# A change to a kernel

A Trainium2 kernel in Tile. Each change is traced through the code before it is run; then its result is given, and at the end why.

## The reference

~~~python
import numpy as np
import jax
import jax.numpy as jnp
def _softmax(x, axis=-1):
    return jax.nn.softmax(x, axis=axis)
def _gelu(x):
    return jax.nn.gelu(x, approximate=True)
def _silu(x):
    return jax.nn.silu(x)
def _sigmoid(x):
    return jax.nn.sigmoid(x)
def _layernorm(x, axis=-1, eps=1e-5):
    m = jnp.mean(x, axis=axis, keepdims=True)
    v = jnp.var(x, axis=axis, keepdims=True)
    return (x - m) / jnp.sqrt(v + eps)
def _scatter_add(tgt, idx, src, axis=0):
    return tgt.at[idx].add(src)
def _segment_sum(src, seg, n):
    return jax.ops.segment_sum(src, seg, n)
kernel_name = 'mk_adj_preln_d2_adj_512_650f68'
def setup_inputs(seed: int = 0):
    np.random.seed(seed)
    _w = jnp.asarray
    def _rec_inputs():
        import jax
        import jax.numpy as jnp
        _gk = jax.random.key(seed)
        x = -0.0005207 + 1.001 * jax.random.normal(jax.random.fold_in(_gk, 1), (2708, 512), jnp.float32)
        _w = (1.0 + jnp.arange(2708, dtype=jnp.float32)) ** -0.5
        _w = _w / _w.mean()
        _pij = jnp.clip(0.00590842 * _w[:, None] * _w[None, :], 0.0, 1.0)
        _a = jax.random.uniform(jax.random.fold_in(_gk, 2), (2708, 2708)) < _pij
        _af = _a.astype(jnp.float32)
        adj = _af
        return x, adj
    x, adj = _rec_inputs()
    def _L0_gnn_setup():
        import jax, jax.numpy as jnp
        import numpy as np
        NEG_INF = -10000000000.0
        LEAKY_ALPHA = 0.2
        key = jax.random.key(seed)
        k1, k2, k3, k4, k5 = jax.random.split(key, 5)
        N, F, H, D = (4096, 512, 8, 64)
        X = jax.random.normal(k1, (N, F), dtype=jnp.float32)
        A = jax.random.randint(k2, (N, N), 0, 2).astype(jnp.float32)
        W = jax.random.normal(k3, (H, F, D), dtype=jnp.float32) * (1.0 / np.sqrt(F))
        b = jnp.zeros((H, D), dtype=jnp.float32)
        a_self = jax.random.normal(k4, (H, D), dtype=jnp.float32) * (1.0 / np.sqrt(D))
        a_neigh = jax.random.normal(k5, (H, D), dtype=jnp.float32) * (1.0 / np.sqrt(D))
        return {'X': X, 'A': A, 'W': W, 'b': b, 'a_self': a_self, 'a_neigh': a_neigh}
    _L0_gnn_all = _L0_gnn_setup()
    _L0_gnn_in = {k: v for k, v in _L0_gnn_all.items() if k in ('W', 'b', 'a_self', 'a_neigh', )}
    del _L0_gnn_all
    def _L1_gnn_setup():
        import jax, jax.numpy as jnp
        import numpy as np
        N, D_IN, D_ATTN, STEPS, P_NUC, TAU = (4096, 512, 64, 2, 0.9, 1.0)
        LN_EPS = 1e-05
        def _xavier(key, shape):
            fan_in, fan_out = (shape[-2], shape[-1])
            lim = np.sqrt(6.0 / (fan_in + fan_out))
            return jax.random.uniform(key, shape, jnp.float32, -lim, lim)
        def _adj_from_feats(Xa, W1, W2, W3):
            Q = Xa @ W1
            K = Xa @ W3
            logits = Q @ W2 @ K.T / TAU
            idx = jnp.argsort(-logits, axis=1)
            vals = jnp.take_along_axis(logits, idx, axis=1)
            csum = jnp.cumsum(jax.nn.softmax(vals, axis=1), axis=1)
            k_i = jnp.sum(csum < P_NUC, axis=1) + 1
            ranks = jnp.arange(logits.shape[1])[None, :]
            keep_sorted = ranks < k_i[:, None]
            inv = jnp.argsort(idx, axis=1)
            keep = jnp.take_along_axis(keep_sorted, inv, axis=1)
            masked = jnp.where(keep, logits, -jnp.inf)
            return jax.nn.softmax(masked, axis=1)
        key = jax.random.key(seed)
        ks = jax.random.split(key, 9)
        return {'X': jax.random.normal(ks[0], (N, D_IN), jnp.float32), 'S': jax.random.uniform(ks[1], (N, N), jnp.float32), 'W1': _xavier(ks[2], (D_IN, D_ATTN)), 'W2': _xavier(ks[3], (D_ATTN, D_ATTN)), 'W3': _xavier(ks[4], (D_IN, D_ATTN)), 'U1': _xavier(ks[5], (STEPS, D_IN, D_IN)), 'U2': _xavier(ks[6], (STEPS, D_IN, D_IN)), 'U3': _xavier(ks[7], (STEPS, D_IN, D_IN)), 'gamma': jnp.ones((D_IN,), jnp.float32), 'beta': jnp.zeros((D_IN,), jnp.float32)}
    _L1_gnn_all = _L1_gnn_setup()
    _L1_gnn_in = {k: v for k, v in _L1_gnn_all.items() if k in ('W1', 'W2', 'W3', 'U1', 'U2', 'U3', 'gamma', 'beta', )}
    del _L1_gnn_all
    return {
        "x": x,
        "adj": adj,
        "L0_gnn_W": _L0_gnn_in["W"],
        "L0_gnn_b": _L0_gnn_in["b"],
        "L0_gnn_a_self": _L0_gnn_in["a_self"],
        "L0_gnn_a_neigh": _L0_gnn_in["a_neigh"],
        "L1_gnn_W1": _L1_gnn_in["W1"],
        "L1_gnn_W2": _L1_gnn_in["W2"],
        "L1_gnn_W3": _L1_gnn_in["W3"],
        "L1_gnn_U1": _L1_gnn_in["U1"],
        "L1_gnn_U2": _L1_gnn_in["U2"],
        "L1_gnn_U3": _L1_gnn_in["U3"],
        "L1_gnn_gamma": _L1_gnn_in["gamma"],
        "L1_gnn_beta": _L1_gnn_in["beta"],
    }
def reference(x, adj, L0_gnn_W, L0_gnn_b, L0_gnn_a_self, L0_gnn_a_neigh, L1_gnn_W1, L1_gnn_W2, L1_gnn_W3, L1_gnn_U1, L1_gnn_U2, L1_gnn_U3, L1_gnn_gamma, L1_gnn_beta):
    import jax
    import jax.numpy as jnp
    def _L0_gnn_ref(X, A, W, b, a_self, a_neigh):
        import jax, jax.numpy as jnp
        import numpy as np
        NEG_INF = -10000000000.0
        LEAKY_ALPHA = 0.2
        feats = jnp.einsum('nf,hfd->hnd', X, W)
        e_self = jnp.einsum('hnd,hd->hn', feats, a_self)
        e_neigh = jnp.einsum('hnd,hd->hn', feats, a_neigh)
        dense = e_self[:, :, None] + e_neigh[:, None, :]
        dense = jnp.where(dense >= 0, dense, LEAKY_ALPHA * dense)
        mask = NEG_INF * (1.0 - A)
        dense = dense + mask[None, :, :]
        attn = jax.nn.softmax(dense, axis=-1)
        out = jnp.einsum('hnm,hmd->hnd', attn, feats) + b[:, None, :]
        H, N, D = out.shape
        out = jnp.transpose(out, (1, 0, 2)).reshape(N, H * D)
        return jax.nn.relu(out)
    def _L1_gnn_ref(X, S, W1, W2, W3, U1, U2, U3, gamma, beta):
        import jax, jax.numpy as jnp
        import numpy as np
        N, D_IN, D_ATTN, STEPS, P_NUC, TAU = (4096, 512, 64, 2, 0.9, 1.0)
        LN_EPS = 1e-05
        def _xavier(key, shape):
            fan_in, fan_out = (shape[-2], shape[-1])
            lim = np.sqrt(6.0 / (fan_in + fan_out))
            return jax.random.uniform(key, shape, jnp.float32, -lim, lim)
        def _adj_from_feats(Xa, W1, W2, W3):
            Q = Xa @ W1
            K = Xa @ W3
            logits = Q @ W2 @ K.T / TAU
            idx = jnp.argsort(-logits, axis=1)
            vals = jnp.take_along_axis(logits, idx, axis=1)
            csum = jnp.cumsum(jax.nn.softmax(vals, axis=1), axis=1)
            k_i = jnp.sum(csum < P_NUC, axis=1) + 1
            ranks = jnp.arange(logits.shape[1])[None, :]
            keep_sorted = ranks < k_i[:, None]
            inv = jnp.argsort(idx, axis=1)
            keep = jnp.take_along_axis(keep_sorted, inv, axis=1)
            masked = jnp.where(keep, logits, -jnp.inf)
            return jax.nn.softmax(masked, axis=1)
        n = X.shape[0]
        S = S + jnp.eye(n, dtype=X.dtype)
        Rf = S / jnp.clip(S.sum(axis=1, keepdims=True), 1e-12)
        Rb = S / jnp.clip(S.sum(axis=0), 1e-12)[:, None]
        Xf, Xb, Xa = (X, X, X)
        Z = jnp.zeros_like(X)
        for s in range(STEPS):
            A = _adj_from_feats(Xa, W1, W2, W3)
            Xf = Rf @ Xf
            Xb = Rb @ Xb
            Xa = A @ Xa
            Z = Z + (Xf @ U1[s] + Xb @ U2[s] + Xa @ U3[s])
        Y = X + Z
        mu = Y.mean(axis=-1, keepdims=True)
        var = Y.var(axis=-1, keepdims=True)
        return (Y - mu) / jnp.sqrt(var + LN_EPS) * gamma + beta
    h = jnp.maximum(_layernorm(x, axis=-1), 0.0)
    x = x + _L0_gnn_ref(h, adj, L0_gnn_W, L0_gnn_b, L0_gnn_a_self, L0_gnn_a_neigh)
    h = jnp.maximum(_layernorm(x, axis=-1), 0.0)
    x = x + _L1_gnn_ref(h, adj, L1_gnn_W1, L1_gnn_W2, L1_gnn_W3, L1_gnn_U1, L1_gnn_U2, L1_gnn_U3, L1_gnn_gamma, L1_gnn_beta)
    return x
~~~

## The kernel

This version passes the check below. Parts that the changes do not touch are left out, as marked.

~~~python
import math
from contextlib import ExitStack
import concourse.bass as bass
import concourse.tile as tile
from concourse import mybir
from concourse.masks import make_identity
from concourse._compat import with_exitstack
F32 = mybir.dt.float32
BF16 = mybir.dt.bfloat16
I32 = mybir.dt.int32
U8 = mybir.dt.uint8
F32R = mybir.dt.float32r
AF = mybir.ActivationFunctionType
OP = mybir.AluOpType
AX = mybir.AxisListType
PSUM = bass.MemoryType.PSUM
DRAM = bass.MemoryType.DRAM
PE = mybir.EngineType.PE
ACT = mybir.EngineType.Activation
DVE = mybir.EngineType.DVE
SP = mybir.EngineType.SP
P = 128
LEAKY_ALPHA = 0.2
LN_EPS = 1e-5
P_NUC = 0.9
X_LO = math.exp(-4.0)
X_HI = 1.003
BISECT_STEPS = 28
GUESS = ((0.715, -0.82, 0.4), (0.711, -0.798, 0.392))
ABOUT = (0.88, 1.0, 1.12)
CURVE = 0.4
CAP = 0.06
AIM = (4.0, 8.0)
ROUNDS = (2, 4)
MORE_ROUNDS = 3
NEXT = (8, 16)
TINY = 2.0 ** -80
ROUND = 1.5 * 2.0 ** 23
# ... lines 39 to 58 left out
):
    nc = tc.nc
    N, D = x.shape
    H, _, DH = w_gat.shape
    DA = w1.shape[1]
    STEPS = u1.shape[0]
    assert D == H * DH == 512 and STEPS == 2 and DA == 64
    KD = D // P
    NT = -(-N // P)
    rows = [min(P, N - i * P) for i in range(NT)]
    cols = [slice(i * P, i * P + rows[i]) for i in range(NT)]
    NFULL = N // P
    NCH = -(-N // 512)
    CW = -(-(-(-N // NCH)) // 4) * 4
    chunks = [(c, min(c + CW, N)) for c in range(0, N, CW)]
    TG = 4
    tgroups = [list(range(g, min(g + TG, NT))) for g in range(0, NT, TG)]
    G = 2
    pairs = [list(range(g, min(g + G, NT))) for g in range(0, NT, G)]
    quads = [list(range(g, min(g + 2 * G, NT))) for g in range(0, NT, 2 * G)]
    dram = ctx.enter_context(tc.tile_pool(name="dram", bufs=1, space=DRAM))
    const = ctx.enter_context(tc.tile_pool(name="const", bufs=1))
    xb_d = dram.tile([N, D], F32, name="xb_d")
    va_d = dram.tile([N, D], F32, name="va_d")
    y_d = dram.tile([N, D], F32, name="y_d")
    kq_d = [dram.tile([P, 2, NT * P], F32, name=f"kq_d{s}") for s in range(STEPS)]
    s_d = dram.tile([NT * P, NT * P], F32, name="s_d")
    vhl_d = dram.tile([NT * P, 2, D], F32, name="vhl_d")
    fhl_d = dram.tile([NT * P, 2, D], F32, name="fhl_d")
    bhl_d = dram.tile([NT * P, 2, D], F32, name="bhl_d")
    tt_d = [dram.tile([P, KD, 2 * G * P], F32, name=f"tt_d{i}") for i in range(len(quads))]
    xa_d = dram.tile([N, D], F32, name="xa_d")
    en_d = dram.tile([H, N], F32, name="en_d")
    rank_d = dram.tile([NT * P], BF16, name="rank_d")
    ident = const.tile([P, P], F32, name="ident")
    make_identity(nc, ident)
    nhalf = const.tile([P, 1], F32, name="nhalf")
    nc.vector.memset(nhalf, -0.5)
    rsum = const.tile([P, NT], F32, name="rsum")
    csum = const.tile([P, NT], F32, name="csum")
    rinv = const.tile([P, NT], F32, name="rinv")
    cinv = const.tile([P, NT], F32, name="cinv")
    ratio = const.tile([P, NT], F32, name="ratio")
    def row_bcast(ap, n):
        return bass.AP(tensor=ap.tensor, offset=ap.offset, ap=[[0, P], [1, n]])
    def moments(pool, src, pr):
        st = pool.tile([P, 6], F32, name="ln_st")
        mv = pool.tile([P, 2], F32, name="ln_mv")
        rs = pool.tile([P, 1], F32, name="ln_rs")
        nc.vector.bn_stats(st[:pr], src)
        nc.vector.bn_aggr(mv[:pr], st[:pr])
        nc.gpsimd.tensor_scalar(rs[:pr], mv[:pr, 1:2], LN_EPS, None, op0=OP.add)
        nc.gpsimd.tensor_tensor(rs[:pr], rs[:pr], nhalf[:pr], OP.pow)
        return mv[:pr, 0:1], rs[:pr]
    def transposed(pool, psum, src, pr, name):
        pt = psum.tile([P, KD, P], F32, name="t")
        for k in range(KD):
            nc.tensor.transpose(pt[:, k, :pr], src[:pr, k * P:(k + 1) * P], ident[:pr, :pr])
        dst = pool.tile([P, KD, P], F32, name=name)
        nc.scalar.copy(dst[:, :, :pr], pt[:, :, :pr])
        return dst
    kw = const.tile([P, KD, 2 * DA], F32, name="kw")
    def project(pool, pk, v_t, t, s, bufs=None):
        pr = rows[t]
        for k in range(KD):
            nc.tensor.matmul(pk[:, :pr], lhsT=kw[:, k, :], rhs=v_t[:, k, :pr], start=(k == 0), stop=(k == KD - 1))
        big = pool.tile([P, P], F32, name="kq_b", bufs=bufs)
        hl = pool.tile([P, 2, P], F32, name="kq_hl", bufs=bufs)
# ... lines 127 to 135 left out
    def split_rows(pool, eng, x, t, to):
        pr = rows[t]
        hl = pool.tile([P, 2, D], F32, name="split_hl")
        if pr < P:
            nc.gpsimd.memset(hl, 0.0)
        nc.vector.tensor_scalar(hl[:pr, 0].bitcast(I32), x.bitcast(I32), -4096, None, op0=OP.bitwise_and)
        eng.tensor_tensor(hl[:pr, 1], x, hl[:pr, 0], op=OP.subtract)
        nc.gpsimd.dma_start(out=to[t * P:(t + 1) * P], in_=hl)
    C = 1.0 - LEAKY_ALPHA
    DV = DH + 1
    HG = 4
    hgroups = [list(range(g, min(g + HG, H))) for g in range(0, H, HG)]
    NB = -(-NT // TG)
# ... lines 149 to 152 left out
    with ExitStack() as l0:
        big = l0.enter_context(tc.tile_pool(name="l0", bufs=1))
        fw = big.tile([P, NT, H, DV], F32, name="fw")
        kk = big.tile([P, NT, H], F32, name="kk")
        b_b = big.tile([P, D], F32, name="b_b")
        fsum = big.tile([P, D], F32, name="fsum")
        lone = big.tile([P, NT], F32, name="lone")
        lone_n = big.tile([P, NT], F32, name="lone_n")
        cpart = big.tile([P, NT, len(tchunks)], F32, name="cpart")
        nc.sync.dma_start(out=b_b, in_=row_bcast(b_gat, D))
        beta_b = big.tile([P, D], F32, name="beta_b")
        nc.sync.dma_start(out=beta_b, in_=row_bcast(beta, D))
        with tc.tile_pool(name="l0w", bufs=1) as wp, tc.tile_pool(name="l0p", bufs=2) as pp, \
                tc.tile_pool(name="l0ps", bufs=2, space=PSUM) as ps:
            def cleared(t):
                pr = rows[t]
                xt = pp.tile([P, D], F32, name="xt", bufs=3)
                nc.sync.dma_start(out=xt[:pr], in_=x[cols[t], :])
                h = pp.tile([P, D], F32, name="h", bufs=3)
                mean, rs = moments(pp, xt[:pr], pr)
                nc.vector.tensor_scalar(h[:pr], xt[:pr], mean, rs, op0=OP.subtract, op1=OP.mult)
                nc.gpsimd.tensor_scalar(h[:pr], h[:pr], 0.0, None, op0=OP.max)
                return h
            hts = [cleared(t) for t in range(min(2, NT))]
            w_sb = wp.tile([P, KD, D], F32, name="w_sb")
# ... lines 178 to 182 left out
            wa = wp.tile([P, KD, 2 * H], F32, name="wa")
            for i, vec in enumerate((a_self, a_neigh)):
                v_b = pp.tile([P, D], F32, name="v_b")
                nc.sync.dma_start(out=v_b, in_=row_bcast(vec, D))
                for k in range(KD):
                    prod = pp.tile([P, D], F32, name="prod")
# ... lines 189 to 193 left out
            w1_sb = wp.tile([P, KD, DA], F32, name="w1_sb")
            w2_sb = wp.tile([DA, DA], F32, name="w2_sb")
            w1_t = wp.tile([DA, KD, P], F32, name="w1_t")
            nc.sync.dma_start(out=w1_sb, in_=w1.rearrange("(k p) a -> p k a", p=P))
            nc.sync.dma_start(out=w2_sb, in_=w2)
            pw_t = ps.tile([P, KD, P], F32, name="tp")[:DA]
# ... lines 200 to 202 left out
            pw = ps.tile([P, D], F32, name="pf")[:, :KD * DA].rearrange("p (k a) -> p k a", k=KD)
# ... lines 204 to 206 left out
            hs = wp.tile([P, KD, NT], F32, name="hs")
            for t in range(NT):
                pr = rows[t]
                h = hts[t]
                pt = ps.tile([P, KD, P], F32, name="tp")
                h_t = pp.tile([P, KD, P], F32, name="h_t")
# ... lines 213 to 219 left out
                pf = ps.tile([P, D], F32, name="pf")
                pe = ps.tile([P, 2 * H], F32, name="pe")
# ... lines 222 to 229 left out
                if t % TG == 0:
                    es = pp.tile([P, TG, H], F32, name="es")
# ... lines 232 to 234 left out
                if t % TG == TG - 1 or t == NT - 1:
                    pr_t = ps.tile([TG * H, P], F32, name="pr_t")
                    nc.tensor.transpose(pr_t, es.rearrange("p t h -> p (t h)"), ident)
                    r_t = pp.tile([TG * H, P], F32, name="r_t")
# ... lines 239 to 245 left out
            hsum = wp.tile([P, KD], F32, name="hsum")
            nc.vector.tensor_reduce(hsum, hs, axis=AX.X, op=OP.add)
            psum_f = ps.tile([P, D], F32, name="pf")
            for k in range(KD):
                hsum_b = pp.tile([P, P], F32, name="hsum_b")
# ... lines 251 to 254 left out
        adjp = l0.enter_context(tc.tile_pool(name="l0adj", bufs=2))
        rbp = l0.enter_context(tc.tile_pool(name="l0r", bufs=2))
        tp = l0.enter_context(tc.tile_pool(name="l0t", bufs=10))
        work = l0.enter_context(tc.tile_pool(name="l0work", bufs=2))
        small = l0.enter_context(tc.tile_pool(name="l0small", bufs=3))
        halves = l0.enter_context(tc.tile_pool(name="l0halves", bufs=1))
        ps_o = l0.enter_context(tc.tile_pool(name="l0pso", bufs=6, space=PSUM))
        ps_t = l0.enter_context(tc.tile_pool(name="l0pst", bufs=1, space=PSUM))
        def row_sums(t):
            pr = rows[t]
            arow = adjp.tile([P, N], F32, name="arow", bufs=1)
            nc.sync.dma_start(out=arow[:pr], in_=adj[cols[t], :])
            nc.scalar.activation(arow[:pr], arow[:pr], AF.Copy, accum_out=rsum[:pr, t:t + 1])
            nc.gpsimd.tensor_scalar(lone[:pr, t:t + 1], rsum[:pr, t:t + 1], 0.0, None, op0=OP.is_equal)
            nc.gpsimd.tensor_scalar(lone_n[:pr, t:t + 1], lone[:pr, t:t + 1], float(N), None, op0=OP.mult)
        def shares(grp, n0, cw):
            r_b = rbp.tile([P, HG, 512], F32, name="r_b")
            nc.sync.dma_start(
                out=r_b[:, :len(grp), :cw],
                in_=bass.AP(tensor=en_d.tensor, offset=en_d.offset + grp[0] * N + n0,
                            ap=[[0, P], [N, len(grp)], [1, cw]]))
            return r_b
        def finished(t, o_t, c0, bank, final):
# ... lines 278 to 280 left out
            def turned():
                xt = work.tile([P, D], F32, name="xt0", bufs=3)
                nc.sync.dma_start(out=xt[:pr], in_=x[cols[t], :])
                held.append(xt)
                for g, grp in enumerate(hgroups):
                    pn = bank(g)
                    pns.append(pn[:, :HG * DV].rearrange("p (h d) -> p h d", h=HG))
                    for i, hd in enumerate(grp):
                        nc.tensor.transpose(pns[g][:pr, i, :], o_t[:, hd, c0:c0 + pr], ident[:DV, :DV])
            def shared():
                den = small.tile([P, H], F32, name="den")
                rden = small.tile([P, H], F32, name="rden")
                o = work.tile([P, D], F32, name="o", bufs=3)
# ... lines 294 to 306 left out
            def normed():
                xt, o = held
                nc.vector.scalar_tensor_tensor(o[:pr], o[:pr], 0.0, xt[:pr], op0=OP.max, op1=OP.add)
                if final:
                    nc.vector.tensor_copy(xt[:pr], o[:pr])
                held.extend(moments(small, o[:pr], pr))
                if not final:
                    with_beta(o)
            def with_beta(o):
                xt = held[0]
                nc.gpsimd.tensor_add(xt[:pr], o[:pr], beta_b[:pr])
                nc.gpsimd.dma_start(out=xb_d[cols[t], :], in_=xt[:pr])
            def cleared():
                _, o, mean, rs = held
                v = work.tile([P, D], F32, name="v", bufs=3)
                held.append(v)
                nc.vector.tensor_scalar(o[:pr], o[:pr], mean, rs, op0=OP.subtract, op1=OP.mult)
                nc.scalar.activation(v[:pr], o[:pr], AF.Relu)
                nc.gpsimd.dma_start(out=va_d[cols[t], :], in_=v[:pr])
            def asked():
                v = held[4]
                pt = bank(0).rearrange("p (k d) -> p k d", k=KD)
                for k in range(KD):
                    nc.tensor.transpose(pt[:, k, :pr], v[:pr, k * P:(k + 1) * P], ident[:pr, :pr])
                v_t = work.tile([P, KD, P], F32, name="v_t", bufs=2)
                nc.scalar.copy(v_t[:, :, :pr], pt[:, :, :pr])
                if not final:
                    split_rows(halves, nc.gpsimd, v[:pr], t, vhl_d)
                project(halves, bank(1), v_t, t, 0, bufs=TG)
            def rest():
                split_rows(halves, nc.vector, held[4][:pr], t, vhl_d)
                with_beta(held[0])
            return [turned, shared, normed, cleared, asked] + [rest] * final
        later = {}
        for ci, tiles in enumerate(tchunks):
# ... lines 342 to 345 left out
            for t in range(NT):
                pr = rows[t]
                a_c.append(adjp.tile([P, 512], F32, name="a_c", bufs=NT + 2))
                nc.sync.dma_start(out=a_c[t][:pr, :cw], in_=adj_t[cols[t], n0:n1])
                s_c = small.tile([P, 512], F32R, name="s_c", bufs=4)
# ... lines 351 to 362 left out
            o_t = work.tile([DV, H, 512], F32, name="o_t", bufs=1)
            for grp, r_b in zip(hgroups, r_bs):
                po = [ps_o.tile([P, 512], F32, name="po")[:DV] for _ in grp]
                for t in range(NT):
                    pr = rows[t]
                    for i, hd in enumerate(grp):
                        e = tp.tile([P, 512], F32, name="e")
# ... lines 370 to 378 left out
            for i, t in enumerate(tiles):
                if final:
                    bank = lambda g: ps_o.tile([P, 512], F32, name="po")
                else:
                    bank = lambda g: ps_t.tile([P, 512], F32, name=f"pn{g}")
# ... lines 384 to 396 left out
        for v, inv in ((rsum, rinv), (csum, cinv)):
# ... lines 398 to 400 left out
    sides = const.tile([P, 2, G], F32, name="sides")
    nc.vector.memset(sides[:, 0], 0.0)
    nc.vector.memset(sides[:, 1], 1.0)
    powers = const.tile([P, STEPS, 2, G], F32, name="powers")
# ... lines 405 to 407 left out
    about = const.tile([P, STEPS, len(ABOUT), G], F32, name="about")
# ... lines 409 to 411 left out
    weights = const.tile([P, G + 1], F32, name="weights")
    for i in range(G + 1):
        nc.vector.memset(weights[:, i:i + 1], float(1 << i))
    NA = len(ABOUT)
    down = const.tile([P, 1], F32, name="down")
    below_d = const.tile([P, P], BF16, name="below_d")
    with tc.tile_pool(name="ramps", bufs=1) as pool:
        ones = pool.tile([P, P], F32, name="ones")
        across = pool.tile([P, P], F32, name="across")
        nc.vector.memset(ones, 1.0)
        nc.vector.tensor_tensor_scan(across, ones, ones, 0.0, OP.add, OP.bypass)
        nc.vector.scalar_tensor_tensor(ones, across, 1.0, ident, op0=OP.mult, op1=OP.mult, accum_out=down)
        nc.vector.tensor_scalar(below_d, across, down, None, op0=OP.is_lt)
    class Logits:
        def __init__(self, pools, s, grp, keys, rank):
            self.pools, self.s, self.grp, self.keys, self.rank = pools, s, grp, keys, rank
            self.p = []
        def queries(self):
            _, small, _ = self.pools
            self.q = []
            for t in self.grp:
                q = small.tile([P, 2, P], F32R, name="q_t", bufs=2 * G)
                for i in range(2):
                    nc.sync.dma_start(out=q[i * DA:(i + 1) * DA].bitcast(F32),
                                      in_=kq_d[self.s][DA:, :, t * P:(t + 1) * P])
                self.q.append(q)
        def products(self):
            wide, small, ps_l = self.pools
            for q, t in zip(self.q, self.grp):
                pr = rows[t]
                p = wide.tile([P, N], F32, name="p", bufs=4)
                for c0, c1 in chunks:
                    pl = ps_l.tile([P, 512], F32, name="t")
                    for i in range(2):
                        nc.tensor.matmul(pl[:, :c1 - c0], lhsT=q[:, i], rhs=self.keys[:, c0:c1],
                                         start=(i == 0), stop=(i == 1))
                    nc.scalar.copy(p[:pr, c0:c1], pl[:pr, :c1 - c0])
                self.p.append(p)
        def exp(self, looks=True):
# ... lines 451 to 453 left out
            self.sums = small.tile([P, 2, G], F32, name="sums")
            self.tot, self.half = self.sums[:, 0], self.sums[:, 1]
            self.pts = small.tile([P, NA, 3, G], F32, name="pts")
            self.th = small.tile([P, NA, G], F32, name="th_a")
            self.thr, self.top, self.cap = (small.tile([P, G], F32, name=n) for n in ("thr", "top", "cap"))
            self.nth = small.tile([P, NA, G], F32, name="nth", bufs=1)
            self.above = small.tile([P, NA, G], F32, name="above", bufs=1)
            self.signs = small.tile([P, NA, G], F32, name="signs", bufs=1)
# ... lines 462 to 465 left out
            nmx = small.tile([P, 2, G], F32, name="nmx1")
# ... lines 467 to 469 left out
            def over(i, func, **kw):
                pr = rows[self.grp[i]]
                junk = small.tile([P, N], U8, name="junk_a", bufs=1)
                nc.scalar.activation(junk[:pr], self.p[i][:pr], func, **kw)
            def root(i, pr):
                nc.scalar.mul(nmx[:pr, 1, i:i + 1], nmx[:pr, 0, i:i + 1], 0.5)
                over(i, AF.Exp, scale=0.5, bias=nmx[:pr, 1, i:i + 1], accum_out=self.half[:pr, i:i + 1])
            def full(i, pr):
                nc.scalar.activation(self.p[i][:pr], self.p[i][:pr], AF.Exp, bias=nmx[:pr, 0, i:i + 1],
                                     accum_out=self.tot[:pr, i:i + 1])
            def points():
                x0 = small.tile([P, 2, G], F32, name="x0")
# ... lines 482 to 492 left out
            def masses():
                gp.tensor_scalar(self.signs, self.signs, 0.5, 0.5 * N, op0=OP.mult, op1=OP.add)
                gp.tensor_tensor(self.signs, self.signs, self.th, op=OP.mult)
                gp.tensor_tensor(self.pts[:, :, 2], self.signs, self.above, op=OP.add)
# ... lines 497 to 500 left out
            if looks:
                steps.append(lambda: None)
                for i, t in enumerate(self.grp):
                    for j in range(NA):
                        for func, to in ((AF.Relu, self.above), (AF.Sign, self.signs)):
                            def look(i=i, j=j, pr=rows[t], func=func, to=to):
                                over(i, func, bias=self.nth[:pr, j, i:i + 1], accum_out=to[:pr, j, i:i + 1])
                            steps.append(look)
                steps.append(masses)
            return steps
    def search(lg, looked, early, late):
# ... lines 512 to 515 left out
        junk = wide.tile([P, -(-N // 4) * 2], F32, name="junk", bufs=1)
        junk_b = junk.bitcast(BF16)[:, :N]
        keep = [wide.tile([P, N], F32, name="keep") for _ in tiles]
        def vec(name, *shape, dtype=F32):
            return small.tile([P, *shape, G], dtype, name=name, bufs=1)
# ... lines 521 to 526 left out
        def aim(dst, th):
            v.scalar_tensor_tensor(dst, th, AIM[s], lg.cap, op0=OP.mult, op1=OP.min)
            v.scalar_tensor_tensor(dst, tot, 1.0 - P_NUC + CURVE, dst, op0=OP.mult, op1=OP.add)
            v.reciprocal(dst, dst)
        def mass(i, pr, th, dst):
            v.scalar_tensor_tensor(junk_b[:pr], ps_[i][:pr], th, ps_[i][:pr],
                                   op0=OP.is_ge, op1=OP.mult, accum_out=dst)
# ... lines 534 to 589 left out
        for rest in begun:
# ... lines 591 to 594 left out
        def choose():
            v.tensor_tensor(low, ends[:, 0, 2], thr, op=OP.is_lt)
            v.tensor_copy(kept[:, 0], ends[:, 1, 0])
            v.tensor_copy(kept[:, 1], ends[:, 1, 2])
            v.copy_predicated(kept[:, 0], low, ends[:, 0, 0])
            v.copy_predicated(kept[:, 1], low, ends[:, 0, 2])
            v.tensor_mul(th, kept[:, 0], kept[:, 0])
            v.tensor_mul(th, th, th)
        choose()
        vn = small.tile([P, G, nx], F32, name="vn", bufs=1)
        sn = small.tile([P, G, nx], F32, name="sn", bufs=1)
        left = vec("left")
        eighth = small.tile([P, G, nx // 8], F32, name="eighth", bufs=1)
        cut = vec("cut")
        den = small.tile([P, G], F32, name="den1")
# ... lines 610 to 614 left out
        flag = small.tile([P, 32], F32, name="flag", bufs=1)
        flag_t = small.tile([P, 32], F32, name="flag_t", bufs=1)
        code = small.tile([P, 1], F32, name="code", bufs=1)
        code_i = small.tile([P, 1], I32, name="code_i", bufs=1)
# ... lines 619 to 622 left out
        def kept_from(i, pr):
            v.scalar_tensor_tensor(keep[i][:pr], ps_[i][:pr], cut[:pr, i:i + 1], ps_[i][:pr],
                                   op0=OP.is_ge, op1=OP.mult, accum_out=den[:pr, i:i + 1])
        def kept_ranked(i, pr):
            v.tensor_scalar(junk_b[:pr], lg.rank[:pr], room[:pr, i:i + 1], TINY, op0=OP.is_ge, op1=OP.mult)
            v.scalar_tensor_tensor(junk_b[:pr], ps_[i][:pr], cut[:pr, i:i + 1], junk_b[:pr],
                                   op0=OP.subtract, op1=OP.is_ge)
            v.scalar_tensor_tensor(keep[i][:pr], junk_b[:pr], 1.0, ps_[i][:pr],
                                   op0=OP.mult, op1=OP.mult, accum_out=den[:pr, i:i + 1])
# ... lines 632 to 681 left out
        def finish(go):
# ... lines 683 to 694 left out
            rest = small.tile([P, G, nx], F32, name="rest", bufs=1)
# ... lines 696 to 776 left out
        rden = small.tile([P, G], F32, name="rden1")
        v.reciprocal(rden, den)
        return keep, rden
    big = ctx.enter_context(tc.tile_pool(name="big", bufs=1))
    va = big.tile([P, NT, D], F32, name="va")
    keys = big.tile([P, N], F32R, name="keys")
    for s in range(STEPS):
        last = s == STEPS - 1
        with ExitStack() as st:
            wide = st.enter_context(tc.tile_pool(name=f"s{s}wide", bufs=2, reuse_waits="tile"))
            sp = st.enter_context(tc.tile_pool(name=f"s{s}sp", bufs=4 if last else 3, reuse_waits="tile"))
            work = st.enter_context(tc.tile_pool(name=f"s{s}work", bufs=2, reuse_waits="tile"))
            up = st.enter_context(tc.tile_pool(name=f"s{s}u", bufs=2, reuse_waits="tile"))
            parts = None if last else st.enter_context(tc.tile_pool(name=f"s{s}parts", bufs=2, reuse_waits="tile"))
            small = st.enter_context(tc.tile_pool(name=f"s{s}small", bufs=2, reuse_waits="tile"))
            ps_t = st.enter_context(tc.tile_pool(name=f"s{s}pst", bufs=2, space=PSUM, reuse_waits="tile"))
            ps_a = st.enter_context(tc.tile_pool(name=f"s{s}psa", bufs=2, space=PSUM, reuse_waits="tile"))
            ps_s = st.enter_context(tc.tile_pool(name=f"s{s}pss", bufs=1, space=PSUM, reuse_waits="tile"))
# ... lines 795 to 798 left out
            if last:
                also = st.enter_context(tc.tile_pool(name="s1also", bufs=1))
            rank = also.tile([P, N], BF16, name="rank") if last else None
            def values():
                for t in range(NT):
                    nc.sync.dma_start(out=va[:rows[t], t, :], in_=(xa_d if last else va_d)[cols[t], :])
            if last:
                g_b = also.tile([P, D], F32, name="g_b")
                nc.sync.dma_start(out=g_b, in_=row_bcast(gamma, D))
            def part(half, b):
# ... lines 809 to 815 left out
                def product(c):
                    if c == 0:
                        half[:] = [ps_s.tile([P, D], F32, name=f"q{i}") for i in range(len(quad) if last else KD)]
                        if last and first:
                            across_t.append(work.tile([P, KD, 2 * G * P], F32, name="tt", bufs=1))
                            nc.sync.dma_start(out=across_t[-1][:, :, :w], in_=tt_d[b // 2][:, :, :w])
                    hl = sp.tile([P, 2, D], F32R, name="hl", bufs=3)
                    nc.sync.dma_start(out=hl.bitcast(F32), in_=hl_d[c * P:(c + 1) * P])
                    s_r = sp.tile([P, 2 * G * P], F32R, name="s_r")
                    nc.sync.dma_start(out=s_r[:, :w].bitcast(F32),
                                      in_=s_d[c * P:(c + 1) * P, quad[0] * P:quad[0] * P + w])
                    for j in range(len(half)):
                        for h in range(2):
                            if last:
                                nc.tensor.matmul(half[j], lhsT=s_r[:, j * P:(j + 1) * P], rhs=hl[:, h],
                                                 start=(c == 0 and h == 0), stop=False)
                            else:
                                nc.tensor.matmul(half[j][:, :w], lhsT=hl[:, h, j * P:(j + 1) * P], rhs=s_r[:, :w],
                                                 start=(c == 0 and h == 0), stop=(c == NT - 1 and h == 1))
                def across():
                    tt = work.tile([P, KD, 2 * G * P], F32, name="tt", bufs=1)
                    for k in range(KD):
                        nc.scalar.copy(tt[:, k, :w], half[k][:, :w])
                    nc.gpsimd.dma_start(out=tt_d[b // 2][:, :, :w], in_=tt[:, :, :w])
                    across_t.append(tt)
                def through(u, k, start):
                    if start and k == 0:
                        half[:] = [ps_s.tile([P, D], F32, name=f"q{i}") for i in range(len(quad))]
                    u_k = up.tile([P, D], F32, name="u_k", bufs=4 if last else 3)
                    nc.sync.dma_start(out=u_k, in_=u[k * P:(k + 1) * P, :])
                    for j in range(len(quad)):
                        nc.tensor.matmul(half[j], lhsT=across_t[-1][:, k, j * P:(j + 1) * P], rhs=u_k,
                                         start=(start and k == 0), stop=(k == KD - 1))
                def scaled(j, inv, to):
                    t = quad[j]
                    pr = rows[t]
                    x = work.tile([P, D], F32, name="xe", bufs=4)
                    nc.scalar.activation(x[:pr], half[j][:pr], AF.Copy, scale=inv[:pr, t:t + 1])
                    split_rows(parts, nc.vector, x[:pr], t, to)
                def summed(j, inv):
                    t = quad[j]
                    pr = rows[t]
                    if first:
                        z = work.tile([P, D], F32, name="z", bufs=6)
                        nc.sync.dma_start(out=z[:pr], in_=y_d[cols[t], :])
                        spread_z[t] = z
                    x = work.tile([P, D], F32, name="xe", bufs=2)
                    nc.scalar.activation(x[:pr], half[j][:pr], AF.Copy, scale=inv[:pr, t:t + 1])
                    z = spread_z[t]
                    nc.gpsimd.tensor_tensor(z[:pr], z[:pr], x[:pr], op=OP.add)
                js = range(len(quad))
                if last:
                    u, inv = (u1[0], rinv) if first else (u2[0], cinv)
                    steps += [lambda c=c: product(c) for c in range(NT)]
                    steps += [lambda k=k: through(u, k, False) for k in range(KD)]
                    steps += [lambda j=j: summed(j, inv) for j in js]
                    return steps
                cut = NT - NT // 5
                steps += [lambda c=c: product(c) for c in (range(cut) if first else range(cut, NT))]
                if not first:
                    steps.append(across)
                    for u, inv, to in ((u1[1], rinv, fhl_d), (u2[1], cinv, bhl_d)):
                        steps += [lambda k=k, u=u: through(u, k, True) for k in range(KD)]
                        steps += [lambda j=j, inv=inv, to=to: scaled(j, inv, to) for j in js]
                return steps
            across_t = []
            spread_z = {}
            def paced(steps, n):
                for step in steps[:n]:
                    step()
                del steps[:n]
            def attended(grp, keep, rden, fills, others, first=3):
                def turned(i, t, cs):
                    pr = rows[t]
                    pt = ps_t.tile([P, TG, P], F32, name="t")
                    at = work.tile([P, TG, P], F32, name="at")
                    for j, c in enumerate(cs):
                        nc.tensor.transpose(pt[:rows[c], j, :pr], keep[i][:pr, cols[c]], ident[:pr, :pr])
                    full = sum(rows[c] == P for c in cs)
                    for r, j0, j1 in ((P, 0, full), (rows[cs[-1]], full, len(cs))):
                        if j0 < j1:
                            nc.scalar.copy(at[:r, j0:j1, :pr], pt[:r, j0:j1, :pr])
                    return at
                steps = [(i, t, cs) for i, t in enumerate(grp) for cs in tgroups]
                at = turned(*steps[0])
                out_ = []
                for n, (i, t, cs) in enumerate(steps):
                    pr = rows[t]
                    nxt = turned(*steps[n + 1]) if n + 1 < len(steps) else None
                    if n >= first:
                        paced(fills, 1 + i if last else 1 if n > 8 else 2)
                    if cs[0] == 0:
                        pa = ps_a.tile([P, D], F32, name="a")
                    for j, c in enumerate(cs):
                        nc.tensor.matmul(pa[:pr], lhsT=at[:rows[c], j, :pr], rhs=va[:rows[c], c, :],
                                         start=(c == 0), stop=(c == NT - 1))
                    if not last or i or len(grp) == 1:
                        paced(others, 1)
                    if not last and i and cs[0] == TG:
                        out_[0] = transposed(up, ps_t, out_[0], rows[grp[0]], "v_t")
                    if cs[-1] == NT - 1:
                        x = work.tile([P, D], F32, name="yo" if last else "xa")
                        nc.scalar.activation(x[:pr], pa[:pr], AF.Copy, scale=rden[:pr, i:i + 1])
                        if last:
                            nc.gpsimd.tensor_tensor(x[:pr], x[:pr], spread_z.pop(t)[:pr], op=OP.add)
                        out_.append(x)
                    at = nxt
                    yield
                return out_
            def rest_of(work_):
                while True:
                    try:
                        next(work_)
                    except StopIteration as done_:
                        return done_.value
            def mixed(grp, xa, others, fills, final=False):
# ... lines 932 to 935 left out
                if final:
                    for i, t in enumerate(grp):
                        project(small, ps_t.tile([P, 512], F32, name="t"), v_t[i], t, s + 1)
                for n in (1, 0):
                    pz = [ps_a.tile([P, D], F32, name="a") for _ in grp]
                    for k in range(KD):
                        u_k = up.tile([P, D], F32, name="u_k", bufs=3)
# ... lines 943 to 948 left out
                    for i, t in enumerate(grp):
                        pr = rows[t]
                        y = work.tile([P, D], F32, name="yo", bufs=4)
# ... lines 952 to 955 left out
                    if n and not final:
                        for i, t in enumerate(grp):
                            project(small, ps_t.tile([P, 512], F32, name="t"), v_t[i], t, s + 1)
            def normed(t, y):
                pr = rows[t]
                mean, rs = moments(small, y[:pr], pr)
                xb = work.tile([P, D], F32, name="xw", bufs=2)
                nc.sync.dma_start(out=xb[:pr], in_=xb_d[cols[t], :])
                def rest():
                    nc.vector.scalar_tensor_tensor(y[:pr], y[:pr], mean, g_b[:pr], op0=OP.subtract, op1=OP.mult)
                    nc.vector.scalar_tensor_tensor(y[:pr], y[:pr], rs, xb[:pr], op0=OP.mult, op1=OP.add)
                    nc.gpsimd.dma_start(out=out[cols[t], :], in_=y[:pr])
                return rest
            def ranks():
                same = wide.tile([P, N], F32, name="keep")
                mask = wide.tile([P, N], F32, name="keep").bitcast(BF16)[:, :(NT + 1) * P]
                junk = wide.tile([P, -(-N // 4) * 2], F32, name="junk", bufs=1).bitcast(BF16)[:, :N]
                own = small.tile([P, NT], F32, name="own", bufs=1)
                rk = small.tile([P, NT], F32, name="rk", bufs=1)
                ramp = sp.tile([P, 2 * G * P], F32R, name="s_r")[:, :P]
# ... lines 976 to 978 left out
                for c0, c1 in chunks:
                    pl = ps_t.tile([P, 512], F32, name="t")
                    nc.tensor.matmul(pl[:, :c1 - c0], lhsT=ramp, rhs=keys[:, c0:c1], start=True, stop=True)
                    nc.scalar.copy(same[:, c0:c1], pl[:, :c1 - c0])
                for cs in tgroups:
                    pt = ps_t.tile([P, TG, P], F32, name="t")
# ... lines 985 to 990 left out
                def counted(ts):
                    for t in ts:
                        pr = rows[t]
                        w = t * P + pr
                        o = (NT - t) * P
                        nc.vector.scalar_tensor_tensor(junk[:pr, :w], same[:pr, :w], own[:pr, t:t + 1],
                                                       mask[:pr, o:o + w], op0=OP.is_equal, op1=OP.mult,
                                                       accum_out=rk[:pr, t:t + 1])
                def spread():
                    pt = ps_t.tile([P, TG, P], F32, name="t")
                    nc.tensor.transpose(pt[:NT, 0], rk, ident)
                    rk_t = small.tile([NT, P], BF16, name="rk_t", bufs=1)
                    nc.scalar.copy(rk_t, pt[:NT, 0])
                    nc.sync.dma_start(out=rank_d.rearrange("(t p) -> t p", p=P), in_=rk_t)
                    nc.sync.dma_start(out=rank, in_=row_bcast(rank_d, N))
# ... lines 1006 to 1009 left out
            NP = len(pairs)
            with tc.manual_schedule(engines={PE, ACT, DVE, SP}):
# ... lines 1012 to 1014 left out
                lg[0].products()
                steps = lg[0].exp(looks=False)
                if last:
                    counted()
                for step in steps:
                    step()
                half = []
                lg += [Logits(pools, s, grp, keys, rank) for grp in pairs[1:2]]
                lg[1].queries()
                for step in part(half, 0):
                    step()
                values()
                done = []
                ready = None
                looks, left = [], []
                for g in range(-1, NP):
                    fills = []
                    held = len(left)
                    paced(left, held // 2)
                    others = left + part(half, g + 2)
                    left = []
                    if g + 2 < NP:
                        lg[g + 2].products()
                    if g + 3 < NP:
                        lg.append(Logits(pools, s, pairs[g + 3], keys, rank))
                        lg[g + 3].queries()
                    norms = [normed(t, y) for t, y in done] if last else []
                    done = []
                    if g >= 0:
                        final = g == NP - 1 and not last
                        att = attended(pairs[g], *ready, fills, others, 3 if g else len(tgroups) + 1)
                    if g == 0:
                        paced(others, held - held // 2)
                        while looks:
                            next(att)
                            paced(looks, 2)
                    def early(g=g):
                        if g + 2 < NP:
                            fills.extend(lg[g + 2].exp())
                        return lambda: [rest() for rest in norms]
                    def late(g=g):
                        if g >= 0:
                            out_ = rest_of(att)
                            if last:
                                done.extend(zip(pairs[g], out_))
                            else:
                                mixed(pairs[g], out_, others, fills, final)
                            while others or fills:
                                paced(others, 2)
                                paced(fills, 1)
                            return
                        if last:
                            spread()
                        paced(fills, 5 + G * NA)
                        paced(others, len(others) if last else NT // 5 + 1 + KD)
                        looks.extend(fills)
                        left.extend(others)
                    if g + 1 < NP:
                        ready = search(lg[g + 1], g >= 0, early, late)
                    else:
                        for rest in norms:
                            rest()
                        late()
                if last:
                    for rest in [normed(t, y) for t, y in done]:
                        rest()
_INS = ['x', 'adj', 'adj_t', 'L0_gnn_W', 'L0_gnn_b', 'L0_gnn_a_self', 'L0_gnn_a_neigh',
        'L1_gnn_W1', 'L1_gnn_W2', 'L1_gnn_W3', 'L1_gnn_U1', 'L1_gnn_U2', 'L1_gnn_U3',
        'L1_gnn_gamma', 'L1_gnn_beta']
_OUTS = [((2708, 512), 'float32')]
def kernel(**inputs):
# ... lines 1086 to 1089 left out
    from concourse.bass_utils import run_bass_kernel_spmd as _run
    nc = _bacc.Bacc("TRN2", target_bir_lowering=False, num_devices=1)
    arrays, args = {}, []
    for name in _INS:
# ... lines 1094 to 1096 left out
        args.append(nc.dram_tensor(f"in_{name}_dram", a.shape, _mybir.dt.from_np(a.dtype), kind="ExternalInput").ap())
    for i, (shape, dtype) in enumerate(_OUTS):
        dt = _mybir.dt.from_np(_np.dtype(dtype))
        args.append(nc.dram_tensor(f"out_{i}_dram", shape, dt, kind="ExternalOutput").ap())
# ... lines 1101 to 1106 left out
~~~

## The check

Each version is built for the chip and then run in the instruction-level simulator with its race detector on. The run must end, and the outputs must be finite and agree with the reference within bounds. A version can fail by a data race, a semaphore race, a deadlock, NaN or inf, wrong values, a read of memory that it has not written, or a refusal by the build. The simulator fills memory that was never written with NaN and refuses most reads of bytes that still belong to an earlier tile. Tile gives a tile its slot at its first write; tiles of one tag take their slots in the order in which the code first writes them, while other ready work may be reordered; a deadlock over slots is found when the kernel is built. The race detector takes semaphore waits and drains, with what follows from them, as order. Queue order serves between TensorE's matmuls and transposes, except in the row-tile case below; on another engine it does not order a compute instruction's write after an earlier compute instruction's read, whatever the distance. It also counts as data races, when nothing orders them, two engines on one PSUM bank and 32-partition quadrant, reads included; two matmuls from different row tiles of one tiling mode into one bank and quadrant; and two Pool instructions in which different Q7 cores both read or both write the same 16 partitions, the cores being counted from each operand's start partition. A wait on an engine's compute instruction covers its earlier compute instructions. Most reads of SBUF or PSUM bytes last written under another tensor's name are refused, padding included.

## Change 1, to the kernel above

~~~diff
--- before.py
+++ after.py
@@ -846,12 +846,14 @@
                     for j in range(len(quad)):
                         nc.tensor.matmul(half[j], lhsT=across_t[-1][:, k, j * P:(j + 1) * P], rhs=u_k,
                                          start=(start and k == 0), stop=(k == KD - 1))
-                def scaled(j, inv, to):
-                    t = quad[j]
-                    pr = rows[t]
-                    x = work.tile([P, D], F32, name="xe", bufs=4)
-                    nc.scalar.activation(x[:pr], half[j][:pr], AF.Copy, scale=inv[:pr, t:t + 1])
-                    split_rows(parts, nc.vector, x[:pr], t, to)
+                def scaled(inv, to, now):
+                    for j, t in enumerate(quad):
+                        pr = rows[t]
+                        x = work.tile([P, D], F32, name="xe", bufs=4)
+                        nc.scalar.activation(x[:pr], half[j][:pr], AF.Copy, scale=inv[:pr, t:t + 1])
+                        pending.append(lambda x=x, t=t, pr=pr: split_rows(parts, nc.vector, x[:pr], t, to))
+                    if now:
+                        paced(pending, len(pending))
                 def summed(j, inv):
                     t = quad[j]
                     pr = rows[t]
@@ -870,15 +872,15 @@
                     steps += [lambda k=k: through(u, k, False) for k in range(KD)]
                     steps += [lambda j=j: summed(j, inv) for j in js]
                     return steps
-                cut = NT - NT // 5
-                steps += [lambda c=c: product(c) for c in (range(cut) if first else range(cut, NT))]
-                if not first:
-                    steps.append(across)
-                    for u, inv, to in ((u1[1], rinv, fhl_d), (u2[1], cinv, bhl_d)):
-                        steps += [lambda k=k, u=u: through(u, k, True) for k in range(KD)]
-                        steps += [lambda j=j, inv=inv, to=to: scaled(j, inv, to) for j in js]
+                if first:
+                    return [lambda c=c: product(c) for c in range(NT)]
+                steps.append(across)
+                for u, inv, to, now in ((u1[1], rinv, fhl_d, True), (u2[1], cinv, bhl_d, False)):
+                    steps += [lambda k=k, u=u: through(u, k, True) for k in range(KD)]
+                    steps.append(lambda inv=inv, to=to, now=now: scaled(inv, to, now))
                 return steps
             across_t = []
+            pending = []
             spread_z = {}
             def paced(steps, n):
                 for step in steps[:n]:
@@ -1026,13 +1028,10 @@
                 values()
                 done = []
                 ready = None
-                looks, left = [], []
+                looks = []
                 for g in range(-1, NP):
                     fills = []
-                    held = len(left)
-                    paced(left, held // 2)
-                    others = left + part(half, g + 2)
-                    left = []
+                    others = part(half, g + 2)
                     if g + 2 < NP:
                         lg[g + 2].products()
                     if g + 3 < NP:
@@ -1044,14 +1043,13 @@
                         final = g == NP - 1 and not last
                         att = attended(pairs[g], *ready, fills, others, 3 if g else len(tgroups) + 1)
                     if g == 0:
-                        paced(others, held - held // 2)
                         while looks:
                             next(att)
                             paced(looks, 2)
                     def early(g=g):
                         if g + 2 < NP:
                             fills.extend(lg[g + 2].exp())
-                        return lambda: [rest() for rest in norms]
+                        return lambda: [rest() for rest in norms] + [paced(pending, len(pending))]
                     def late(g=g):
                         if g >= 0:
                             out_ = rest_of(att)
@@ -1066,9 +1064,8 @@
                         if last:
                             spread()
                         paced(fills, 5 + G * NA)
-                        paced(others, len(others) if last else NT // 5 + 1 + KD)
+                        paced(others, len(others))
                         looks.extend(fills)
-                        left.extend(others)
                     if g + 1 < NP:
                         ready = search(lg[g + 1], g >= 0, early, late)
                     else:
~~~

### Trace

1. The hunks in order.
 - `scaled` changes from one step per tile to one step per quad. It writes all the `xe` tiles (tag `xe`, 4 slots), then queues `split_rows` closures on `pending`, and drains them on the spot only if `now`.
 - The step list of `part` in the first layer changes: the first half of a quad now runs all `range(NT)` products; the second half is `across`, `through`, `scaled(now=True)`, `through`, `scaled(now=False)`. DRAM written: `fhl_d`, `bhl_d`, `tt_d`.
 - A new list `pending = []` is made once per step s.
 - `left` and `held` go away: the outer `others` is `part(half, g + 2)` alone.
 - The `paced(others, held - held // 2)` at g = 0 is removed.
 - The lambda that `early` returns now also drains `pending`.
 - At g = -1, `late` emits all of `others`, with nothing carried.

2. Sizes. N = 2708 gives NT = 22 with 20 rows in the last tile. `pairs` has 11 entries, so NP = 11. `quads` has 6 entries: tiles 0-3, 4-7, 8-11, 12-15, 16-19, and 20-21. The head of `part` is left out, but `tt_d[b // 2]` together with two halves per quad gives b = 0..11. The outer loop asks for b = g + 2, and b = 0 is taken before the loop.

3. Product coverage. Before, the first half ran c = 0..17 (cut = 22 - 4 = 18) and the second 18..21. Now b even runs c = 0..21. `start=(c == 0 and h == 0)` and `stop=(c == NT - 1 and h == 1)` both fall in that one half, and `across` copies `half[k]` at the head of the next part. The accumulation group is therefore complete before `across`. For quad 0, b = 0 is emitted whole by `for step in part(half, 0)`, and b = 1 at g = -1 by `paced(others, len(others))`. For quad 1, b = 2 runs in `late(0)`, or partly through `next(att)`, and b = 3 in `late(1)`. The `while others or fills` loop empties each list before the next g, so parts cannot interleave wrongly.

4. Banks. `half[:] = [ps_s.tile(...)]` takes q0..q3 with one slot each. Does new work take a bank while an old tile still needs it? The second `through(u, 0, True)` follows the first `scaled`, whose four ACT activations read `half[j]` at emission. These reads are not deferred; only `split_rows` on `x` is. Tile orders the matmul write after them, so the bank reuse closes on `nc.scalar.activation(x[:pr], half[j][:pr], ...)`.

5. Slots of `xe`. At g = -1, `scaled(..., True)` makes x for tiles 0..3, filling 4 slots, then emits four splits. The second `scaled` first-writes four more: each waits for one of the splits just emitted, which depend on ACT copies emitted before them. Four closures stay in `pending`, holding all four slots. The next `scaled` is in b = 3 at g = 1. If the lambda of `search` at g = 0 has run by then, the slots have readers ahead in DVE order and there is no cycle. `split_hl` has 2 slots released by Pool-queue DMAs, with a reader emitted for each. No deadlock shows here.

6. Closures. `x=x, t=t, pr=pr` are bound; `to` belongs to the particular call of `scaled`, so each closure keeps its own `fhl_d` or `bhl_d`. `paced` deletes a prefix after running it, and the nested `paced(pending, len(pending))` works on a different list. Padding of tile 21 is still handled by the memset in `split_rows`, since pr = 20 < 128.

7. Who drains `pending` on the last trips? There are two drains: the `now` branch of `scaled`, and the lambda returned by `early`. The latter reaches the machine only through `search`, called under `if g + 1 < NP`.
 - g = 8: `others` = part 10 (first half of quad 5, products only).
 - g = 9: `others` = part 11: `across`, four `through`, `scaled(rinv, fhl_d, True)`, four `through`, `scaled(cinv, bhl_d, False)`. `late(9)` emits it through `rest_of(att)`. Two closures are appended, for tiles 20 and 21 of `bhl_d`.
 - g = 10: g + 1 = 11 = NP, so the `else` branch runs: `for rest in norms: rest()` and `late()`. No `search`, so no `early` and no drain. Part 12 has no quad and so can contribute no `scaled`.
 After the loop only `if last:` stands, which is false for s = 0.

8. Could the lambda of g = 9 run after `late(9)` inside the same `search`? The body that calls `early`, its result and `late` is left out in part. Printed is `for rest in begun:` before `choose()`, while the later ranked stage reads `lg.rank`, which `late(-1)` fills through `spread()`. The names and the placement point to the early result being consumed before `late`, but the two call lines themselves are not printed. With that order, the lambda at g = 9 finds `pending` holding nothing from part 11, and two closures are lost. With the opposite order they would be drained.

9. Consequence under the likely order. `pending = []` sits inside the loop over s, so step 1 begins with a fresh list and the two closures vanish. Rows 20 * 128 to 22 * 128 of `bhl_d` have no writer: its only writer is `split_rows(..., to)` with `to=bhl_d`. In step 1, `product(c)` for c = 20 and 21 of a backward part does `nc.sync.dma_start(out=hl.bitcast(F32), in_=hl_d[c * P:(c + 1) * P])`. The first such part is b = 1 at g = -1. It would load bytes that were never written, and those go into `half[j]` through the matmuls. `fhl_d` is whole, because `now=True` drained it.

10. Remaining places. Removing `left` drops no wait, since Tile generates the waits from tile accesses. At g = 0, `next(att)` with `paced(looks, 2)` keeps its count of 11 emitted fills first. For s = 1, `pending` stays empty, so the extra term in the lambda does nothing there. The concatenation `[...] + [paced(...)]` evaluates both sides, so the norms still run.

11. Weighing. Products, banks, `xe` slots and closures hold. The end of the loop does not on the likely reading: the last quad's backward split is queued at g = 9 and g = 10 has no drain. Only an unseen call order in `search` could rescue it. The forecast is that step 1 reads two row blocks of `bhl_d` that were never written. The simulator's NaN fill could show up as NaN, but the first event is the unwritten read.

Verdict before the run: it reads memory that it has not written, or goes out of bounds (chance of passing: 20 in 100).

### Result

The version produced NaN or inf.

~~~text
NonfiniteError: bhl_d_68 has 131072 nan elements, 100%
~~~

## Trying a fix

Steps 7 to 9 found this fault: the refused source is `bhl_d`, and 131072 = 128 * 2 * 512 is exactly one row block, all unwritten. The tail of `part` 11 needs a drain at g = 10, where the `else` branch runs without `search`.

~~~diff
--- before.py
+++ after.py
@@ -1072,4 +1072,5 @@
                         for rest in norms:
                             rest()
+                        paced(pending, len(pending))
                         late()
                 if last:
~~~

At g = 10 the added line emits the two splits for tiles 20 and 21 before step 1 replaces the list, so all 22 blocks of `bhl_d` have a writer. Their `xe` tiles were written in `late(9)` and the two `split_hl` slots recycle through DMAs already emitted, so no slot cycle is added. In step 1 the list is empty. The remaining risk is a second fault hidden behind the NaN, in the unprinted body of `search`. Chance of passing: 88 in 100.

The patched version passed the check.

The pass confirms that the two splits queued for tiles 20 and 21 were what was missing; the patched version was not run on a chip. That `late(9)` wrote their `xe` tiles rests on the left-out head of `part`. The patch cures the fault and gives up no part of the change. By the code, the drain could also stand after the loop over g; that was not run.

## Why change 1 failed

The rule comes from the code and the runs: a deferred write must be emitted before its list is dropped, on whichever branch the last trip takes. In the kernel before the change, `scaled` called `split_rows` in the same step as the ACT copy, so emitting every step of `part` also emitted every write. A chip would be harmed too, by the code: the block's previous DRAM contents enter the matmuls. That is not run.

The trace in hindsight. The trace reached the real cause, and the failure came out as NaN, the form that step 11 mentioned for the unwritten read. Step 7 decided it: two closures are queued at g = 9 and g = 10 has no drain. Step 8 rested on the unprinted order of `early` and `late` inside `search`; the failure and the pass of the patched version bear out the order that it took as likely. Step 7's part 12 and step 9's choice of `bhl_d` at b = 1 rest on the left-out head of `part`.

To carry over. When a change queues writes on a list that another branch drains, follow the last loop trip: check that each final append is followed by a drain, on the branch taken there or after the loop, before the list is recreated.
